# A change to a kernel

A Trainium2 kernel in raw Bass. Each change is traced through the code before it is run; then its result is given, and at the end why.

## The inputs

The reference program's inputs, by name, type and shape:

~~~text
x: float32 [1250, 1024]
src: int32 [21250]
dst: int32 [21250]
edge_weight: float32 [21250]
L0_gnn_bias: float32 [1024]
L1_gnn_rms_w: float32 [1024]
L1_gnn_W_down: float32 [1024, 256]
L1_gnn_Wl: float32 [256, 256]
L1_gnn_Wr: float32 [256, 256]
L1_gnn_att: float32 [4, 64]
L1_gnn_W_up: float32 [256, 1024]
L2_gnn_W: float32 [1024, 1024]
L2_gnn_b: float32 [1024]
L3_gnn_W_self0: float32 [1024, 1024]
L3_gnn_W_neigh0: float32 [1024, 1024]
L3_gnn_b0: float32 [1024]
L3_gnn_W_self1: float32 [1024, 1024]
L3_gnn_W_neigh1: float32 [1024, 1024]
L3_gnn_b1: float32 [1024]
~~~

## The kernel

This version passes the check below. Parts that the changes do not touch are left out, as marked.

~~~python
from contextlib import ExitStack
import concourse.bass as bass
from concourse import mybir
DT = mybir.dt
F32, F32R, I32 = DT.float32, DT.float32r, DT.int32
ALU = mybir.AluOpType
ACT = mybir.ActivationFunctionType
AX = mybir.AxisListType
P = 128
NODES, EDGES = 1250, 21250
FEAT, HID, HEADS = 1024, 256, 4
HEAD_DIM = HID // HEADS
BLOCKS = -(-NODES // P)
ROWS = BLOCKS * P
KB = FEAT // P
HALF = 512
PAIR = 2 * P
SUB = 63
SUBS = -(-NODES // SUB)
# ... lines 20 to 28 left out
CELL_COLS = CELL * BLOCKS
BATCH = 4
# ... lines 31 to 35 left out
KH = HID // P
# ... lines 37 to 44 left out
class Memory:
    def __init__(self, nc, ctx, stage):
        self.nc, self.ctx, self.stage, self.named, self.gathered = nc, ctx, stage, [], []
    def sb(self, name, shape, dtype=F32):
        return self.ctx.enter_context(self.nc.sbuf_tensor(f"{self.stage}_{name}", shape, dtype))
    def ps(self, name, shape):
        return self.ctx.enter_context(self.nc.psum_tensor(f"{self.stage}_{name}", shape, F32))
    def sem(self, name):
        self.named.append(self.ctx.enter_context(self.nc.semaphore(f"{self.stage}_{name}")))
        return self.named[-1]
    def sems(self, name, n=2):
        return [self.sem(f"{name}{i}") for i in range(n)]
# ... lines 57 to 59 left out
    def clear(self):
        numbers = sorted(sem.num for sem in self.named)
        ends = [n for n in numbers if n + 1 not in numbers]
        if self.gathered:
            low = min(sem.num for sem in self.gathered)
# ... lines 65 to 68 left out
def setup(nc, io, g):
    with ExitStack() as ctx:
# ... lines 71 to 97 left out
        ranges_loaded, att_loaded, made, ident_step = (
            m.sem(n) for n in "ranges_loaded att_loaded made ident_step".split())
        found_ready, found_turned, most_ready, most_turned = (
            m.sem(n) for n in "found_ready found_turned most_ready most_turned".split())
        one_ready = m.sem("one_ready")
# ... lines 103 to 251 left out
def build_graph(nc, g, edge_fields, wt_d):
# ... lines 253 to 255 left out
    with nc.Fori(0, rounds), ExitStack() as ctx:
# ... lines 257 to 269 left out
        counts = [m.sb(f"counts{s}", [CELL_COLS, BATCH * P]) for s in range(2)]
# ... lines 271 to 275 left out
        fields_here = m.sem("fields_here")
        m.gathered = [fields_here]
        key_made, part_made, weight_made, fields_turned, weight_turned, weight_kept = (
            m.sem(n) for n in "key_made part_made weight_made fields_turned weight_turned weight_kept".split())
        hot_ready, weighted_ready, counted, cells_done, counts_out, turned, added, weight_out = (
            m.sem(n) for n in "hot_ready weighted_ready counted cells_done counts_out turned added weight_out".split())
        degrees_summed, rooted, weight_stored, counts_stored = (
            m.sem(n) for n in "degrees_summed rooted weight_stored counts_stored".split())
# ... lines 284 to 309 left out
        def _(dve):
# ... lines 311 to 317 left out
            nc.vector.tensor_tensor(key[:, :], key[:, :], src_high[:, :], ALU.add).then_inc(key_made, 1)
# ... lines 319 to 325 left out
            def make_hot(b):
# ... lines 327 to 329 left out
                for hot, held, width in ((key_hot[s], edge_key, CELL_COLS), (src_hot[s], edge_src, P)):
                    wide = [P, 2 * BATCH, width]
                    last = nc.vector.tensor_tensor(
# ... lines 333 to 335 left out
            def add_counts(b):
                nodes = slice(b * BATCH * CELL, (b + 1) * BATCH * CELL)
                held = g["counts_t"][:, :, nodes]
                dve.wait_ge(turned, b + 1)
                nc.vector.tensor_tensor(held, turn_ps[b % 2][:, 0:BATCH * CELL_COLS].rearrange("p (n a) -> p a n", a=BLOCKS),
                                        held.bitcast(F32), ALU.add).then_inc(added, 1)
            def add_weights(b):
                held = g["weights_held"][0:CELL_COLS, b, :]
                dve.wait_ge(cells_done, b + 1)
                nc.vector.tensor_tensor(held, weight_ps[b % 2][:, :], held, ALU.add).then_inc(weight_out, 1)
# ... lines 346 to 356 left out
            dve.sem_inc(rooted, 1)
# ... lines 358 to 363 left out
        def _(act):
# ... lines 365 to 381 left out
            def take_counts(b):
                act.wait_ge(counted, b + 1)
                if b >= 2:
                    act.wait_ge(turned, b - 1)
                nc.scalar.activation(counts[b % 2][:, :], count_ps[b % 2][:, :], ACT.Copy).then_inc(counts_out, 1)
# ... lines 387 to 395 left out
        def _(pe):
# ... lines 397 to 406 left out
            def add_cells(b):
# ... lines 408 to 426 left out
                else:
                    pe.wait_ge(counted, b + 1)
                    pe.sem_inc(cells_done, 1)
            def turn_cells(b):
# ... lines 431 to 437 left out
                last.then_inc(turned, 1)
# ... lines 439 to 455 left out
def skewed(engine, early, late, weight=None):
# ... lines 457 to 469 left out
def unrolled(engine, parts, weights=None):
# ... lines 471 to 476 left out
    for tile in range(BLOCKS):
        for when, part in parts:
            ahead = tile + 1 if when == "early" else tile
            if ahead < BLOCKS:
                part(ahead, ahead % 2, ahead // 2 + 1)
def plain(engine, step):
# ... lines 483 to 490 left out
def rows(dram, tile):
    return dram[bass.ds(tile * P, P), :]
class Moves:
# ... lines 494 to 497 left out
    def load(self, name, dram, shape, dtype=F32):
        tiles = self.m.sb(name, [P, 2] + shape, dtype)
        ready, free = self.m.sems(f"{name}_ready"), self.m.sems(f"{name}_free")
        self.loads.append((dram, tiles, ready, free))
        return tiles, ready, free
    def store(self, name, dram):
        tiles = self.m.sb(name, [P, 2, FEAT])
        ready, stored = self.m.sems(f"{name}_ready"), self.m.sems(f"{name}_stored")
        self.store_of = (dram, tiles, ready, stored)
        return tiles, ready, stored
    def program(self, sp, weight):
        dram_out, out, ready_out, stored = self.store_of
        for u in range(2):
            sp.sem_inc(stored[u], 16)
        def load(tile, u, n):
            for dram, tiles, ready, free in self.loads:
# ... lines 514 to 517 left out
                sp.dma_start(dst.bitcast(F32), rows(dram, tile)).then_inc(ready[u], 16)
        def store(tile, u, n):
            sp.wait_ge(ready_out[u], n)
            sp.dma_start(rows(dram_out, tile), out[:, u, :]).then_inc(stored[u], 16)
# ... lines 522 to 524 left out
        with sp.Fori(1, BLOCKS // 2) as i:
            n = sp.snap(i + 1)
            before = sp.snap(i)
# ... lines 528 to 532 left out
        for u in range(2):
            sp.wait_ge(stored[u], 16 * (BLOCKS // 2 + 1))
class WeightSplit:
    SLOTS = 4
    def __init__(self, m, name, dram, width, blocks=KB, scale=None):
        self.dram, self.width, self.blocks, self.scale = dram, width, blocks, scale
        self.hi = m.sb(f"{name}_hi", [P, blocks, width], F32R)
        self.lo = m.sb(f"{name}_lo", [P, blocks, width], F32R)
        self.raw = m.sb(f"{name}_raw", [P, self.SLOTS, width])
        self.raw_ready = m.sems(f"{name}_raw_ready", self.SLOTS)
        self.raw_free = m.sem(f"{name}_raw_free")
        self.hi_ready = m.sem(f"{name}_hi_ready")
    def load(self, sp):
        for k in range(self.blocks):
            if k >= self.SLOTS:
                sp.wait_ge(self.raw_free, k - self.SLOTS + 1)
            sp.dma_start(self.raw[:, k % self.SLOTS, :], self.dram[k * P:(k + 1) * P, :])\
                .then_inc(self.raw_ready[k % self.SLOTS], 16)
    def high(self, act, nc, blocks=None):
        for k in blocks or range(self.blocks):
            act.wait_ge(self.raw_ready[k % self.SLOTS], 16 * (k // self.SLOTS + 1))
            scale = 1.0 if self.scale is None else self.scale[:, k:k + 1]
            nc.scalar.activation(self.hi[:, k, :], self.raw[:, k % self.SLOTS, :], ACT.Copy, scale=scale)\
                .then_inc(self.hi_ready, 1)
    def low(self, dve, nc):
        for k in range(self.blocks):
            dve.wait_ge(self.hi_ready, k + 1)
            scale = 1.0 if self.scale is None else self.scale[:, k:k + 1]
            nc.vector.scalar_tensor_tensor(out=self.lo[:, k, :], in0=self.raw[:, k % self.SLOTS, :], scalar=scale,
                                           in1=self.hi[:, k, :].bitcast(F32), op0=ALU.mult,
                                           op1=ALU.subtract).then_inc(self.raw_free, 1)
    def wait(self, pe, k):
        pe.wait_ge(self.raw_free, k + 1)
def product(nc, out, hi, lo, split, width=FEAT):
    step = min(width, HALF)
    for k in range(split.blocks):
        split.wait(nc.tensor, k)
# ... lines 570 to 575 left out
class Norm:
    def __init__(self, m):
# ... lines 578 to 580 left out
        self.var_ready, self.std_ready = m.sem("ln_var_ready"), m.sem("ln_std_ready")
# ... lines 582 to 595 left out
def dense_stage(nc, g, name, x_d, y_d, bias_d, weight_d, normed=False, parts_out=None):
    with ExitStack() as ctx:
# ... lines 598 to 600 left out
        x, x_ready, x_free = moves.load("x", x_d, [FEAT])
        if normed:
            added, added_ready, added_free = moves.load("added", x_d, [FEAT])
        y, y_ready, y_stored = moves.store("y", y_d)
# ... lines 605 to 610 left out
        bias_ready = m.sem("bias_ready")
        turned = m.sems("turned")
        if normed:
            moves.free_when(x, turned)
        hi_ready = m.sems("hi_ready")
        lo_ready = m.sems("lo_ready")
        multiplied = m.sems("multiplied")
        y_ps_free = m.sems("y_ps_free")
        hi_kept = m.sems("hi_kept")
# ... lines 620 to 625 left out
        def _(pe):
            for u in range(2):
                pe.sem_inc(multiplied[u], 1)
                pe.sem_inc(turned[u], 1)
            def turn(tile, u, n):
                pe.wait_ge(x_ready[u], times16(pe, n))
# ... lines 632 to 634 left out
                last.then_inc(turned[u], 1)
            def multiply(tile, u, n):
                pe.wait_ge(lo_ready[u], n)
                pe.wait_ge(y_ps_free[u], n)
                product(nc, y_ps[u], xt_hi[:, u], xt_lo[:, u], w).then_inc(multiplied[u], 1)
            skewed(pe, turn, multiply)
        @block.scalar
        def _(act):
            load_table(nc, g, ACT.Sqrt if norm else ACT.Copy)
            def early(tile, u, n):
                act.wait_ge(turned[u], plus(act, n, 1))
# ... lines 646 to 657 left out
        def _(dve):
            for u in range(2):
                dve.sem_inc(y_ps_free[u], 1)
                dve.sem_inc(added_free[u] if norm else x_free[u], 1)
            dve.wait_ge(bias_ready, 16)
            def early(tile, u, n):
                dve.wait_ge(hi_ready[u], n)
                nc.vector.tensor_tensor(xt_lo[:, u].rearrange("p b n -> p (b n)"), xt_ps[u][:, :],
                                        xt_hi[:, u].rearrange("p b n -> p (b n)").bitcast(F32),
                                        ALU.subtract).then_inc(lo_ready[u], 1)
                if parts_out:
                    dve.wait_ge(hi_kept[u], n)
                    nc.vector.tensor_tensor(parts_out[1][:, bass.ds(tile, 1), :], x[:, u, :],
                                            parts_out[0][:, bass.ds(tile, 1), :].bitcast(F32), ALU.subtract)\
                        .then_inc(x_free[u], 1)
            def late(tile, u, n):
                more, whole = plus(dve, n, 1), plus(dve, tile, 1)
                dve.wait_ge(y_stored[u], times16(dve, n))
                dve.wait_ge(multiplied[u], more)
                nc.vector.tensor_tensor(y[:, u, :], y_ps[u][:, :], bias[:, :], ALU.add)\
                    .then_inc(y_ps_free[u], 1)
                if norm:
# ... lines 680 to 684 left out
                    norm.program(dve, nc, y[:, u, :], y[:, u, :], whole).then_inc(y_ready[u], 1)
                else:
                    dve.drain()
                    dve.sem_inc(y_ready[u], 1)
            skewed(dve, early, late, lambda: w.low(dve, nc))
def project_stage(nc, g, x_d, rms_d, down_d, left_d, right_d, att_row_d, xl_d, xr_d, loop_d, best, summed):
    EARLY = BLOCKS - 2
    with ExitStack() as ctx:
# ... lines 693 to 717 left out
        s = {n: m.sem(n) for n in names.split()}
        x_ready = m.sems("x_ready", BLOCKS)
        xl_stored = m.sems("xl_stored")
        xr_stored = m.sems("xr_stored")
        block = m.block()
        @block.sync
        def _(sp):
            sp.dma_start(rms_w[:, :], rms_d).then_inc(s["rms_ready"], 16)
            for u in range(2):
                sp.sem_inc(xl_stored[u], 16)
                sp.sem_inc(xr_stored[u], 48)
                sp.dma_start(x[:, u, :], rows(x_d, u)).then_inc(x_ready[u], 16)
# ... lines 730 to 732 left out
            for tile in range(2, BLOCKS):
                sp.dma_start(x[:, tile, :], rows(x_d, tile)).then_inc(x_ready[tile], 16)
            sp.dma_start(att_row[:, :], att_row_d.partition_broadcast(P)).then_inc(s["att_ready"], 16)
            def store(tile):
                u = tile % 2
                sp.wait_ge(s["xl_ready"], tile + 1)
                sp.dma_start(rows(xl_d, tile), xl[:, u, :]).then_inc(xl_stored[u], 16)
                sp.wait_ge(s["xr_whole"], tile + 1)
                for d, part in zip(xr_d, xr):
                    sp.dma_start(rows(d, tile), part[:, u, :].bitcast(F32)).then_inc(xr_stored[u], 16)
                sp.dma_start(rows(loop_d, tile), loop_score[:, u, :]).then_inc(xr_stored[u], 16)
# ... lines 744 to 753 left out
            def stored(tiles):
                for u in range(2):
                    sp.wait_ge(xl_stored[u], 16 * (tiles // 2 + 1))
                    sp.wait_ge(xr_stored[u], 48 * (tiles // 2 + 1))
# ... lines 758 to 767 left out
        def _(pe):
            def turn(tile, u, n):
                pe.wait_ge(x_ready[tile], 16)
# ... lines 771 to 773 left out
                last.then_inc(s["turned"], 1)
            def multiply(tile, u, n):
                pe.wait_ge(s["lo_ready"], plus(pe, tile, 1))
                product(nc, down_ps, xt_hi, xt_lo, w, width=HID).then_inc(s["multiplied"], 1)
# ... lines 778 to 783 left out
            def multiply_down(tile, u, n):
# ... lines 785 to 788 left out
                product(nc, xr_ps, dt_hi, dt_lo, right, width=HID).then_inc(s["xl_whole"], 1)
# ... lines 790 to 792 left out
        def _(act):
# ... lines 794 to 798 left out
            def take_turned(tile, u, n):
                c = plus(act, tile, 1)
                act.wait_ge(x_ready[tile], 16)
                act.wait_ge(s["turned"], c)
# ... lines 803 to 823 left out
        def _(dve):
            dve.sem_inc(s["xr_ready"], 1)
            nc.vector.memset(best[:, :, :], 0.0)
            nc.vector.memset(summed[:, :, :, :], 1.0).then_inc(s["best_clear"], 1)
# ... lines 828 to 831 left out
            def take_turned(tile, u, n):
                dve.wait_ge(s["hi_ready"], plus(dve, tile, 1))
                nc.vector.tensor_tensor(xt_lo[:, :, :].rearrange("p b n -> p (b n)"), xt_ps[:, :],
                                        xt_hi[:, :, :].rearrange("p b n -> p (b n)").bitcast(F32),
                                        ALU.subtract).then_inc(s["lo_ready"], 1)
# ... lines 837 to 844 left out
            def take_down(tile, u, n):
                dve.wait_ge(s["dt_hi_ready"], plus(dve, tile, 1))
                nc.vector.tensor_tensor(dt_lo[:, :, :].rearrange("p b n -> p (b n)"), dt_ps[:, :],
                                        dt_hi[:, :, :].rearrange("p b n -> p (b n)").bitcast(F32),
                                        ALU.subtract).then_inc(s["dt_lo_ready"], 1)
            def take_xr(tile, u, n):
# ... lines 851 to 862 left out
                nc.vector.tensor_reduce(loop_score[:, u, :].rearrange("p (t k) -> p k t", t=2),
                                        loop_sum[:, :].rearrange("p (k t d) -> p k t d", k=KH, t=2),
                                        AX.X, ALU.add).then_inc(s["xr_whole"], 1)
            unrolled(dve, [("late", take_down), ("early", take_turned), ("late", take_xr),
                              ("early", scale_down)], split_low)
def attention_stage(nc, g, src_d, dst_d, xl_d, xr_d, best, summed, mixed_d):
# ... lines 869 to 871 left out
    with nc.Fori(0, rounds) as again, ExitStack() as ctx:
# ... lines 873 to 894 left out
        mixed = slots("mixed", [SUB, HID])
# ... lines 896 to 900 left out
        cleared, nothing_made, nothing_stored = (m.sem(n) for n in "cleared nothing_made nothing_stored".split())
        src_ready, dst_ready, dst_wide_ready, xr_ready = (
            m.sems(f"{n}_ready", k) for n, k in (("src", 3), ("dst", 3), ("dst_wide", 2), ("xr", 3)))
        got_ready = [m.sems(f"got_ready{s}_", PAIRS_HELD) for s in range(3)]
        m.gathered = [sem for slot in got_ready for sem in slot]
        hot_t_ready, message_ready, scaled_ready, bent_ready, bent_r_ready, scored, maxed = (
            m.sem(n) for n in "hot_t_ready message_ready scaled_ready bent_ready bent_r_ready scored maxed".split())
        shift_ready, shifted, clamp_ready, exp_ready, keep_ready, hot_ready = (
            m.sem(n) for n in "shift_ready shifted clamp_ready exp_ready keep_ready hot_ready".split())
        weighed, mixed_in, out_ready = (m.sem(n) for n in "weighed mixed_in out_ready".split())
        mixed_stored = m.sems("mixed_stored")
        block = m.block(gpsimd_works=True)
        @block.sync
        def _(sp):
# ... lines 915 to 937 left out
            def store(j):
                sp.wait_ge(out_ready, j + 1)
                sp.dma_start(mixed_d[j * SUB:(j + 1) * SUB, :], mixed[j % 2][:, :])\
                    .then_inc(mixed_stored[j % 2], 16)
# ... lines 942 to 945 left out
            sp.dma_start(mixed_d[SUB * SUBS:ROWS, :], nothing[:, :]).then_inc(nothing_stored, 16)
# ... lines 947 to 966 left out
        def _(pe):
# ... lines 968 to 988 left out
            def score(i):
# ... lines 990 to 995 left out
                nc.tensor.matmul(spread_ps[b][:, :, :], g["mask"][:, :],
                                 hot_t[j % 3][:, q * PAIR:(q + 1) * PAIR].unsqueeze(1)
                                 .to_broadcast([P, KH, PAIR]), start=True, stop=False, skip_group_check=True)
                pe.wait_ge(bent_ready, i + 1)
                for u in range(2):
                    for k in range(KH):
# ... lines 1002 to 1006 left out
                for k in range(KH):
                    last = nc.tensor.matmul(spread_ps[b][:, k, :], g["att_wide"][:, k, :],
                                            bent_r[c][:, k * PAIR:(k + 1) * PAIR], start=False,
                                            stop=(k == KH - 1), skip_group_check=True)
                last.then_inc(scored, 1)
            def take_shift(j):
# ... lines 1013 to 1017 left out
                for t in range(2):
                    last = nc.tensor.matmul(score_ps[j % 2][0:SUB, SUB_TILES, t * KH:(t + 1) * KH],
# ... lines 1020 to 1083 left out
        def _(dve):
# ... lines 1085 to 1110 left out
            def take_best(j):
# ... lines 1112 to 1120 left out
                nc.vector.tensor_tensor(fall[b][:, :], best[:, j, :], now, ALU.subtract)
                nc.vector.tensor_tensor(shift[b][:, :, :], now.unsqueeze(2).to_broadcast([P, KH, 2]),
                                        g["part_sign"][:, :].unsqueeze(1).to_broadcast([P, KH, 2]), ALU.mult)
                dve.drain()
                dve.sem_inc(shift_ready, 1)
# ... lines 1126 to 1149 left out
            def finish(j):
                b = j % 2
                whole = summed[:, j]
# ... lines 1153 to 1157 left out
                nc.vector.tensor_tensor(whole, mix_ps[b][:, :, :], whole, ALU.add)
                dve.drain()
                nc.vector.tensor_scalar(inverse[:, :], whole[:, :, HEAD_DIM], 1e-16, None, ALU.add)
# ... lines 1161 to 1165 left out
                nc.vector.tensor_tensor(mixed[b][:, :].rearrange("p (h d) -> p h d", h=HEADS), whole[:, :, 0:HEAD_DIM],
# ... lines 1167 to 1173 left out
                if q == 3 and 1 <= j <= SUBS:
                    clamp(j - 1)
                if 2 <= i < LAST + 2:
                    take_max(i - 2)
                if q == 0 and j + 1 < SUBS:
                    find_nodes(j + 1)
                if q == 1 and 1 <= j <= SUBS:
                    take_best(j - 1)
                if q == 2 and 1 <= j <= SUBS:
                    find_edges(j - 1)
                if q == 3 and 1 <= j <= SUBS:
                    weigh(j - 1, 0)
                if q == 4 and 1 <= j <= SUBS:
                    weigh(j - 1, 1)
                if q == 1 and j >= 2:
                    finish(j - 2)
UP, GCN, SELF, HIDDEN, LAST_KIND = "up", "gcn", "self", "hidden", "last"
def layers_stage(nc, g, io, mixed_d, x1_d, x2_d, x3_d, self_d, hidden_d, out_d):
# ... lines 1192 to 1206 stand in the diff
                  if kind in (HIDDEN, LAST_KIND) or (kind in (GCN, SELF) and t == 0)]
    def aggregates(n):
        return n < len(UNITS) and UNITS[n][0] in AGGREGATES
    def side_number(n):
        return max(i for i, first in enumerate(SIDE_UNITS) if first <= n)
    with ExitStack() as ctx:
        m = Memory(nc, ctx, "layers")
        parts = [m.sb(f"parts_{x}", [P, BLOCKS, FEAT], F32R) for x in ("hi", "lo")]
        w_hi = m.sb("w_hi", [P, KB, FEAT], F32R)
        w_lo = m.sb("w_lo", [P, KB, FEAT], F32R)
        raw = m.sb("raw", [P, RAWS, FEAT])
# ... lines 1218 to 1225 stand in the diff
        norm = Norm(m)
# ... lines 1227 to 1237 stand in the diff
        scaled_ready, part_hi_ready, parts_whole = (
            m.sem(n) for n in "scaled_ready part_hi_ready parts_whole".split())
        def turned_tiles(n):
            kind, t = UNITS[n]
            if kind == UP:
                return [tile[:, t % 2 * KH:(t % 2 + 1) * KH, :] for tile in (turned_hi[0], turned_lo[0])]
# ... lines 1244 to 1277 stand in the diff
                if before:
                    sp.wait_ge(side_free, before)
# ... lines 1280 to 1317 stand in the diff
                kind, t = UNITS[n]
                before = AGGREGATE_UNITS.index(n)
                if kind == GCN:
                    pe.wait_ge(loop_added, t + 1)
                else:
                    pe.wait_ge(counts_ready, 16 * (before + 1))
                if before:
                    pe.wait_ge(mean_ready, before)
                tiles_made = BLOCKS * (before // BLOCKS + 1)
                order = [(k, part) for k in range(BLOCKS) for part in parts]
                for i, (k, part) in enumerate(order):
                    if t == 0 and part is parts[0] and k in (0, BLOCKS - 1):
                        pe.wait_ge(parts_whole, tiles_made - (1 if k == 0 else 0))
                    for a in (0, HALF):
                        last = nc.tensor.matmul(sum_ps[:, a:a + HALF], counts[:, k, :], part[:, k, a:a + HALF],
                                                start=(i == 0), stop=(i == len(order) - 1))
                last.then_inc(summed, 1)
            def turn(n):
                kind, t = UNITS[n]
                blocks = KH if kind == UP else KB
                if n:
                    pe.wait_ge(lo_ready, n)
                if kind in AGGREGATES:
# ... lines 1341 to 1348 stand in the diff
                for k in range(blocks):
                    last = nc.tensor.transpose(turn_ps[:, k * P:(k + 1) * P], rows_in[:, k * P:(k + 1) * P],
                                               g["ident"][:, :])
                last.then_inc(turned, 1)
            def multiply(n):
                kind, t = UNITS[n]
                s = n // BLOCKS
                _, begin, end = WEIGHTS[s]
                hi, lo = turned_tiles(n)
                pe.wait_ge(lo_ready, n + 1)
                if n >= 2:
                    pe.wait_ge(y_ps_free, n - 1)
                for k in range(end - begin):
                    if t == 0:
                        pe.wait_ge(raw_free, FIRST_RAW[s] + k + 1)
                    for p, (rows_in, w) in enumerate(((hi, w_hi), (hi, w_lo), (lo, w_hi))):
                        for a in (0, HALF):
                            last = nc.tensor.matmul(y_ps[n % 2][:, a:a + HALF], rows_in[:, k, :],
# ... lines 1367 to 1371 left out
            def prepare(n):
                if aggregates(n):
                    add_up(n)
                elif n < len(UNITS):
                    turn(n)
            prepare(0)
            for n in range(len(UNITS)):
                if aggregates(n):
                    turn(n)
                if n != BLOCKS - 1:
                    prepare(n + 1)
                multiply(n)
                if n == BLOCKS - 1:
                    prepare(n + 1)
        def wait_weight_free(engine, s, k):
            if s == 0:
                return
            begin_before, end_before = WEIGHTS[s - 1][1:]
            slot = WEIGHTS[s][1] + k
            if slot < begin_before:
                return
            if slot == end_before - 1:
                engine.wait_ge(multiplied, s * BLOCKS)
            else:
                done = sum(end - begin - 1 for _, begin, end in WEIGHTS[:s - 1])
                engine.wait_ge(w_free, done + slot - begin_before + 1)
# ... lines 1398 to 1405 stand in the diff
                    nc.scalar.activation(w_hi[:, WEIGHTS[s][1] + k, :], raw[:, r % RAWS, :], ACT.Copy)\
                        .then_inc(w_hi_ready, 1)
            def take_turned(n):
                kind, t = UNITS[n]
                hi, _ = turned_tiles(n)
                act.wait_ge(turned, n + 1)
                before = n if kind in AGGREGATES else n - 1
                if before > 0:
                    act.wait_ge(multiplied, before)
                width = KH * P if kind == UP else KB * P
                nc.scalar.activation(hi.rearrange("p b n -> p (b n)"), turn_ps[:, 0:width], ACT.Copy)\
                    .then_inc(hi_ready, 1)
                if kind == SELF:
                    nc.scalar.activation(parts[0][:, t, :], x[:, x_slot(n), :], ACT.Copy).then_inc(part_hi_ready, 1)
            def take_mean(n):
                kind, t = UNITS[n]
                act.wait_ge(summed, AGGREGATE_UNITS.index(n) + 1)
                act.wait_ge(turned, n)
                nc.scalar.activation(plain[:, :], sum_ps[:, :], ACT.Copy,
                                     scale=g["root" if kind == GCN else "inverse"][:, t:t + 1]).then_inc(mean_ready, 1)
            def prepare(n):
                if aggregates(n):
                    take_mean(n)
                elif n < len(UNITS):
                    take_turned(n)
            def scale_rows(n):
                act.wait_ge(y_ready, n + 1)
                if n >= 1:
                    act.wait_ge(parts_whole, n)
                nc.scalar.activation(plain[:, :], y[:, n % 2, :], ACT.Copy, scale=g["root"][:, n:n + 1])\
                    .then_inc(scaled_ready, 1)
                act.wait_ge(scaled_ready, n + 1)
                nc.scalar.activation(parts[0][:, n, :], plain[:, :], ACT.Copy).then_inc(part_hi_ready, 1)
            high(0)
            prepare(0)
            for n, (kind, t) in enumerate(UNITS):
                last, s = t == BLOCKS - 1, n // BLOCKS
                if aggregates(n):
                    take_turned(n)
                if n != BLOCKS - 1:
                    prepare(n + 1)
                if last and 0 < s < len(KINDS) - 1:
                    high(s + 1)
                if kind in NORMED:
# ... lines 1450 to 1465 stand in the diff
                kind, t = UNITS[n]
                hi, lo = turned_tiles(n)
                width = KH * P if kind == UP else KB * P
                dve.wait_ge(hi_ready, n + 1)
                nc.vector.tensor_tensor(lo.rearrange("p b n -> p (b n)"), turn_ps[:, 0:width],
                                        hi.rearrange("p b n -> p (b n)").bitcast(F32), ALU.subtract)\
                    .then_inc(lo_ready, 1)
                if kind == SELF:
                    whole = BLOCKS * (1 + [s for s, k in enumerate(KINDS) if k == SELF].index(n // BLOCKS)) + t
                    dve.wait_ge(part_hi_ready, whole + 1)
                    nc.vector.tensor_tensor(parts[1][:, t, :], x[:, x_slot(n), :], parts[0][:, t, :].bitcast(F32),
                                            ALU.subtract).then_inc(parts_whole, 1)
                    dve.wait_ge(parts_whole, whole + 1)
                    dve.sem_inc(x_free[x_slot(n)], 1)
            def add_loops(n):
                _, t = UNITS[n]
                dve.wait_ge(counts_ready, 16 * (AGGREGATE_UNITS.index(n) + 1))
                nc.vector.tensor_tensor(counts[:, t, :], counts[:, t, :].bitcast(F32), g["ident"][:, :], ALU.add)\
                    .then_inc(loop_added, 1)
            def late(n):
# ... lines 1486 to 1500 stand in the diff
                    nc.vector.tensor_tensor(out, product, side[:, :], ALU.add).then_inc(y_ps_free, 1)
                    dve.drain()
# ... lines 1503 to 1515 stand in the diff
                elif kind == HIDDEN:
                    nc.vector.tensor_scalar(out, out, 0.0, None, ALU.max).then_inc(y_ready, 1)
                else:
                    norm.program(dve, nc, out, out, NORMED_UNITS.index(n) + 1).then_inc(y_ready, 1)
            low(0)
            take_turned(0)
            for n, (kind, t) in enumerate(UNITS):
                last, s = t == BLOCKS - 1, n // BLOCKS
                if aggregates(n):
                    take_turned(n)
                if n + 1 < len(UNITS) and not aggregates(n + 1):
                    take_turned(n + 1)
                if n + 2 < len(UNITS) and UNITS[n + 2][0] == GCN and n + 2 != BLOCKS + 1:
                    add_loops(n + 2)
                if last and 0 < s < len(KINDS) - 1:
# ... lines 1531 to 1537 stand in the diff
        return nc.dram_tensor(name, shape, F32, kind="Internal").ap()
    x1_d, x2_d, x3_d = (dram(f"x{n}_d", [ROWS, FEAT]) for n in (1, 2, 3))
    self_d, hidden_d = dram("self_d", [ROWS, FEAT]), dram("hidden_d", [ROWS, FEAT])
    xl_d, mixed_d = dram("xl_d", [ROWS, HID]), dram("mixed_d", [ROWS, HID])
    xr_d = [dram(f"xr_{x}_d", [ROWS, HID]) for x in ("hi", "lo")]
    loop_d = dram("loop_d", [ROWS, HEADS])
    wt_d = dram("wt_d", [WEIGHT_BATCHES * BATCH * CELL, ROWS])
    with ExitStack() as ctx:
        m = Memory(nc, ctx, "all")
        g = {
            "ident": m.sb("ident", [P, P]),
            "ident_r": m.sb("ident_r", [P, P], F32R),
            "eps": m.sb("eps", [P, 1]),
            "rms_eps": m.sb("rms_eps", [P, 1]),
            "one": m.sb("one", [P, 1]),
            "table_loaded": m.sb("table_loaded", [P, 1]),
            "degree": m.sb("degree", [P, BLOCKS]),
            "root": m.sb("root", [P, BLOCKS]),
            "inverse": m.sb("inverse", [P, BLOCKS]),
            "counts_d": dram("counts_d", [ROWS, BLOCKS * P]),
            "own_loaded": m.sem("own_loaded"),
        }
        with ExitStack() as edges:
            m = Memory(nc, edges, "edges")
            g |= {
# ... lines 1563 to 1566 left out
                "att_wide": m.sb("att_wide", [P, KH, P], F32R),
                "att_pick": m.sb("att_pick", [P, KH, HEADS]),
# ... lines 1569 to 1579 left out
            dense_stage(nc, g, "first", io["x"], x1_d, io["L0_gnn_bias"], weight_d=wt_d[:, 0:FEAT], normed=True)
            with ExitStack() as inner:
                m = Memory(nc, inner, "heads")
                best = m.sb("best", [P, SUBS, KH])
                summed = m.sb("summed", [SUB, SUBS, HEADS, HEAD_DIM + 1])
                project_stage(nc, g, x1_d, io["rms_cols"], io["L1_gnn_W_down"], io["L1_gnn_Wl"],
                              io["L1_gnn_Wr"], io["L1_gnn_att"], xl_d, xr_d, loop_d, best, summed)
                attention_stage(nc, g, io["src_held"], io["dst_held"], xl_d, xr_d, best, summed, mixed_d)
        layers_stage(nc, g, io, mixed_d, x1_d, x2_d, x3_d, self_d, hidden_d, out)
def kernel(**inputs):
# ... lines 1590 to 1600 left out
    arrays = {
        "x": np.concatenate([np.asarray(inputs["x"]), np.zeros((ROWS - NODES, FEAT), np.float32)]),
# ... lines 1603 to 1617 left out
    out = nc.dram_tensor("out", (ROWS, FEAT), F32, kind="ExternalOutput").ap()
# ... lines 1619 to 1621 left out
~~~

## The check

Each version is built for the chip and then run in the instruction-level simulator with its race detector on. The run must end, and the outputs must be finite and agree with the reference within bounds. A version can fail by a data race, a semaphore race, a deadlock, NaN or inf, wrong values, a read of memory that it has not written, or a refusal by the build. The simulator fills memory that was never written with NaN and refuses most reads of bytes that still belong to an earlier tile.

## Change 1, to the kernel above

~~~diff
--- before.py
+++ after.py
@@ -1192,15 +1192,14 @@
     KINDS = (UP, GCN, SELF, HIDDEN, SELF, LAST_KIND)
     AGGREGATES, NORMED = (GCN, HIDDEN, LAST_KIND), (UP, GCN, LAST_KIND)
     UNITS = [(kind, t) for kind in KINDS for t in range(BLOCKS)]
-    RAWS = 3
+    RAWS, MIXED_SLOTS, UP_SLOTS, SPLIT_EARLY = 3, BLOCKS // KH, 3, KB - KH
     WEIGHTS = [(io["L1_gnn_W_up"], KB - KH, KB)] + [(io[name], 0, KB) for name in (
         "L2_gnn_W", "L3_gnn_W_self0", "L3_gnn_W_neigh0", "L3_gnn_W_self1", "L3_gnn_W_neigh1")]
     FIRST_RAW = [sum(end - begin for _, begin, end in WEIGHTS[:s]) for s in range(len(WEIGHTS) + 1)]
-    LOADED_X = (x1_d, x2_d, x3_d, None, hidden_d, x3_d)
     STORED = (x2_d, x3_d, self_d, hidden_d, self_d, out_d)
-    X_MADE_BY = (None, 0, 1, None, 3, 1)
     BIASES = (None, io["L2_gnn_b"], io["L3_gnn_b0"], None, io["L3_gnn_b1"], None)
-    X_UNITS = [n for n, (kind, t) in enumerate(UNITS) if LOADED_X[n // BLOCKS] is not None]
+    SELF_UNITS = [n for n, (kind, t) in enumerate(UNITS) if kind == SELF]
+    REST_UNITS = [n for n, (kind, t) in enumerate(UNITS) if kind in (GCN, LAST_KIND)]
     AGGREGATE_UNITS = [n for n, (kind, t) in enumerate(UNITS) if kind in AGGREGATES]
     NORMED_UNITS = [n for n, (kind, t) in enumerate(UNITS) if kind in NORMED]
     SIDE_UNITS = [n for n, (kind, t) in enumerate(UNITS)
@@ -1218,8 +1217,10 @@
         x = m.sb("x", [P, 2, FEAT])
         y = m.sb("y", [P, 2, FEAT])
         side = m.sb("side", [P, FEAT])
+        rest = m.sb("rest", [P, FEAT])
         counts = m.sb("counts", [P, BLOCKS, P], F32R)
-        mixed = m.sb("mixed", [P, 2, HID])
+        mixed = [counts[:, KH * i:KH * (i + 1), :].rearrange("p b n -> p (b n)").bitcast(F32)
+                 for i in range(MIXED_SLOTS)]
         turned_hi = [m.sb(f"turned_hi{s}", [P, KB, P], F32R) for s in range(2)]
         turned_lo = [m.sb(f"turned_lo{s}", [P, KB, P], F32R) for s in range(2)]
         plain = m.sb("plain", [P, FEAT])
@@ -1227,11 +1228,12 @@
         sum_ps = m.ps("sum_ps", [P, FEAT])
         turn_ps = m.ps("turn_ps", [P, KB * P])
         y_ps = [m.ps(f"y_ps{s}", [P, FEAT]) for s in range(2)]
-        x_ready, x_free, y_stored, mixed_ready = (m.sems(n) for n in "x_ready x_free y_stored mixed_ready".split())
-        raw_ready = m.sems("raw_ready", RAWS)
-        m.gathered = raw_ready
-        side_ready, counts_ready, side_free, loop_added, raw_free = (
-            m.sem(n) for n in "side_ready counts_ready side_free loop_added raw_free".split())
+        x_ready, x_free, up_stored = (m.sems(n) for n in "x_ready x_free up_stored".split())
+        mixed_ready, up_ready = m.sems("mixed_ready", MIXED_SLOTS), m.sems("up_ready", UP_SLOTS)
+        raw_ready, y_stored = m.sems("raw_ready", RAWS), m.sems("y_stored")
+        m.gathered = raw_ready + y_stored
+        rest_ready, rest_free, up_free, side_ready, counts_ready, side_free, loop_added, raw_free = (
+            m.sem(n) for n in "rest_ready rest_free up_free side_ready counts_ready side_free loop_added raw_free".split())
         w_hi_ready, w_free, turned, hi_ready, lo_ready, summed, mean_ready, multiplied, y_ps_free, y_ready = (
             m.sem(n) for n in "w_hi_ready w_free turned hi_ready lo_ready summed mean_ready multiplied y_ps_free "
             "y_ready".split())
@@ -1244,34 +1246,52 @@
             s = 1 if kind == SELF and n % 2 == 0 else 0
             return turned_hi[s][:, :, :], turned_lo[s][:, :, :]
         def x_slot(n):
-            return X_UNITS.index(n) % 2
+            return n % 2
         def x_loaded(n):
-            return 16 * (X_UNITS.index(n) // 2 + 1)
+            return 16 * (SELF_UNITS.index(n) // 2 + 1)
+        def up_tile(t):
+            return (x[:, 0, :], x[:, 1, :], rest[:, :])[t % UP_SLOTS]
+        def stored(engine, n):
+            if n < BLOCKS:
+                engine.wait_ge(up_stored[n % 2], 16 * (n // 2 + 1))
+            else:
+                engine.wait_ge(y_stored[n % 2], 16 * ((n - BLOCKS) // 2 + 1))
         block = m.block(gpsimd_works=True)
         @block.sync
         def _(sp):
-            def stored(n):
-                sp.wait_ge(y_stored[n % 2], 16 * (n // 2 + 1))
-            def load_first(n):
-                kind, t = UNITS[n]
-                if kind in AGGREGATES:
-                    before = AGGREGATE_UNITS.index(n)
-                    if before:
-                        sp.wait_ge(summed, before)
-                    sp.dma_start(counts[:, :, :].rearrange("p b n -> p (b n)").bitcast(F32), rows(g["counts_d"], t))\
-                        .then_inc(counts_ready, 16)
-                if kind == UP:
-                    if t >= 2:
-                        sp.wait_ge(turned, n - 1)
-                    sp.dma_start(mixed[:, t % 2, :], rows(mixed_d, t)).then_inc(mixed_ready[t % 2], 16)
-                if n in X_UNITS:
-                    before = X_UNITS.index(n)
-                    if before >= 2:
-                        sp.wait_ge(x_free[before % 2], before // 2)
-                    made_by = X_MADE_BY[n // BLOCKS]
-                    if made_by is not None:
-                        stored(made_by * BLOCKS + t)
-                    sp.dma_start(x[:, x_slot(n), :], rows(LOADED_X[n // BLOCKS], t)).then_inc(x_ready[x_slot(n)], 16)
+            def load_mixed(t):
+                if t >= MIXED_SLOTS:
+                    sp.wait_ge(turned, t - MIXED_SLOTS + 1)
+                sp.dma_start(mixed[t % MIXED_SLOTS], rows(mixed_d, t)).then_inc(mixed_ready[t % MIXED_SLOTS], 16)
+            def load_up(t):
+                if t >= UP_SLOTS:
+                    sp.wait_ge(up_free, t - UP_SLOTS + 1)
+                sp.dma_start(up_tile(t), rows(x1_d, t)).then_inc(up_ready[t % UP_SLOTS], 16)
+            def load_counts(n):
+                before = AGGREGATE_UNITS.index(n)
+                if before:
+                    sp.wait_ge(summed, before)
+                else:
+                    sp.wait_ge(turned, BLOCKS)
+                sp.dma_start(counts[:, :, :].rearrange("p b n -> p (b n)").bitcast(F32),
+                             rows(g["counts_d"], UNITS[n][1])).then_inc(counts_ready, 16)
+            def load_x(n):
+                before, t = SELF_UNITS.index(n), UNITS[n][1]
+                if before >= 2:
+                    sp.wait_ge(x_free[n % 2], before // 2)
+                else:
+                    sp.wait_ge(up_free, BLOCKS)
+                stored(sp, (n // BLOCKS - 1) * BLOCKS + t)
+                sp.dma_start(x[:, x_slot(n), :], rows(STORED[n // BLOCKS - 1], t)).then_inc(x_ready[x_slot(n)], 16)
+            def load_rest(n):
+                before, t = REST_UNITS.index(n), UNITS[n][1]
+                if before:
+                    sp.wait_ge(rest_free, before)
+                else:
+                    sp.wait_ge(up_free, BLOCKS)
+                made_by = 0 if UNITS[n][0] == GCN else 1
+                stored(sp, made_by * BLOCKS + t)
+                sp.dma_start(rest[:, :], rows(STORED[made_by], t)).then_inc(rest_ready, 16)
             def load_side(n):
                 kind, t = UNITS[n]
                 before = SIDE_UNITS.index(n)
@@ -1280,38 +1300,79 @@
                 if kind in (GCN, SELF):
                     sp.dma_start(side[:, :], BIASES[n // BLOCKS].partition_broadcast(P)).then_inc(side_ready, 16)
                 else:
-                    stored((n // BLOCKS - 1) * BLOCKS + t)
+                    stored(sp, (n // BLOCKS - 1) * BLOCKS + t)
                     sp.dma_start(side[:, :], rows(self_d, t)).then_inc(side_ready, 16)
-            load_first(0)
-            load_first(1)
+            for t in range(UP_SLOTS):
+                load_mixed(t)
+                load_up(t)
+            for t in range(UP_SLOTS, MIXED_SLOTS):
+                load_mixed(t)
             load_side(BLOCKS)
-            for n, (kind, t) in enumerate(UNITS):
-                if n + 2 < len(UNITS):
-                    load_first(n + 2)
-                sp.wait_ge(y_ready, n + 1)
-                sp.dma_start(rows(STORED[n // BLOCKS], t), y[:, n % 2, :]).then_inc(y_stored[n % 2], 16)
-                if n + 1 in SIDE_UNITS and n + 1 > BLOCKS:
+            for t in range(BLOCKS):
+                if t + MIXED_SLOTS < BLOCKS:
+                    load_mixed(t + MIXED_SLOTS)
+                if t == BLOCKS - 2:
+                    load_counts(BLOCKS)
+                sp.wait_ge(y_ready, t + 1)
+                sp.dma_start(rows(x2_d, t), y[:, t % 2, :]).then_inc(up_stored[t % 2], 16)
+                if t + UP_SLOTS < BLOCKS:
+                    load_up(t + UP_SLOTS)
+            load_rest(BLOCKS)
+            load_counts(BLOCKS + 1)
+            for n in range(BLOCKS, len(UNITS)):
+                if aggregates(n + 2) and UNITS[n + 2][1]:
+                    load_counts(n + 2)
+                for ahead in (n + 2, n + BLOCKS - 2):
+                    if ahead in SELF_UNITS and (ahead == n + 2) == (UNITS[ahead][1] >= 2):
+                        load_x(ahead)
+                if aggregates(n + BLOCKS // 2) and UNITS[n + BLOCKS // 2][1] == 0:
+                    load_counts(n + BLOCKS // 2)
+                if n + 1 in REST_UNITS:
+                    load_rest(n + 1)
+                if n + 1 in SIDE_UNITS:
                     load_side(n + 1)
-            for s in range(2):
-                sp.wait_ge(y_stored[s], 16 * (len(UNITS) // 2))
         @block.gpsimd
         def _(pool):
-            def load_raw(s):
-                for k in range(WEIGHTS[s][2] - WEIGHTS[s][1]):
-                    r = FIRST_RAW[s] + k
-                    if r >= RAWS:
-                        pool.wait_ge(raw_free, r - RAWS + 1)
-                    pool.dma_start(raw[:, r % RAWS, :], WEIGHTS[s][0][k * P:(k + 1) * P, :])\
-                        .then_inc(raw_ready[r % RAWS], 16)
-                    if r == RAWS + KH - 1:
-                        scaled_low()
-            def scaled_low():
-                for t in range(BLOCKS):
-                    pool.wait_ge(part_hi_ready, t + 1)
-                    nc.gpsimd.tensor_tensor(parts[1][:, t, :], plain[:, :], parts[0][:, t, :].bitcast(F32),
-                                            ALU.subtract).then_inc(parts_whole, 1)
-            for s in range(len(WEIGHTS)):
-                load_raw(s)
+            def load_raw(s, k):
+                r = FIRST_RAW[s] + k
+                if r >= RAWS:
+                    pool.wait_ge(raw_free, r - RAWS + 1)
+                pool.dma_start(raw[:, r % RAWS, :], WEIGHTS[s][0][k * P:(k + 1) * P, :])\
+                    .then_inc(raw_ready[r % RAWS], 16)
+            def scaled_low(t):
+                pool.wait_ge(part_hi_ready, t + 1)
+                nc.gpsimd.tensor_tensor(parts[1][:, t, :], plain[:, :], parts[0][:, t, :].bitcast(F32),
+                                        ALU.subtract).then_inc(parts_whole, 1)
+            def weight_low(k):
+                r = FIRST_RAW[1] + k
+                pool.wait_ge(w_hi_ready, r + 1)
+                nc.gpsimd.tensor_tensor(w_lo[:, k, :], raw[:, r % RAWS, :], w_hi[:, k, :].bitcast(F32),
+                                        ALU.subtract).then_inc(raw_free, 1)
+            def store(n):
+                pool.wait_ge(y_ready, n + 1)
+                pool.dma_start(rows(STORED[n // BLOCKS], UNITS[n][1]), y[:, n % 2, :]).then_inc(y_stored[n % 2], 16)
+            for k in range(KH):
+                load_raw(0, k)
+            for k in range(RAWS):
+                load_raw(1, k)
+            for t in range(BLOCKS):
+                scaled_low(t)
+                if 1 <= t <= SPLIT_EARLY:
+                    weight_low(t - 1)
+                    if t - 1 + RAWS < KB:
+                        load_raw(1, t - 1 + RAWS)
+            for s in range(1, len(KINDS)):
+                if s + 1 < len(KINDS):
+                    for k in range(RAWS):
+                        load_raw(s + 1, k)
+                for t in range(BLOCKS - 1):
+                    store(s * BLOCKS + t)
+                if s + 1 < len(KINDS):
+                    for k in range(RAWS, KB):
+                        load_raw(s + 1, k)
+                store(s * BLOCKS + BLOCKS - 1)
+            for n in range(2):
+                pool.wait_ge(y_stored[n], 16 * ((len(UNITS) - BLOCKS) // 2))
         @block.tensor
         def _(pe):
             def add_up(n):
@@ -1341,8 +1402,8 @@
                     pe.wait_ge(mean_ready, AGGREGATE_UNITS.index(n) + 1)
                     rows_in = plain
                 elif kind == UP:
-                    pe.wait_ge(mixed_ready[t % 2], 16 * (t // 2 + 1))
-                    rows_in = mixed[:, t % 2, :]
+                    pe.wait_ge(mixed_ready[t % MIXED_SLOTS], 16 * (t // MIXED_SLOTS + 1))
+                    rows_in = mixed[t % MIXED_SLOTS]
                 else:
                     pe.wait_ge(x_ready[x_slot(n)], x_loaded(n))
                     rows_in = x[:, x_slot(n), :]
@@ -1398,8 +1459,8 @@
         @block.scalar
         def _(act):
             load_table(nc, g, ACT.Sqrt)
-            def high(s):
-                for k in range(WEIGHTS[s][2] - WEIGHTS[s][1]):
+            def high(s, blocks=None):
+                for k in blocks or range(WEIGHTS[s][2] - WEIGHTS[s][1]):
                     r = FIRST_RAW[s] + k
                     act.wait_ge(raw_ready[r % RAWS], 16 * (r // RAWS + 1))
                     wait_weight_free(act, s, k)
@@ -1450,16 +1511,20 @@
                     norm.root(act, nc, g, NORMED_UNITS.index(n) + 1)
                 if kind == UP:
                     scale_rows(n)
+                    if t < SPLIT_EARLY:
+                        high(1, [t])
                 if n == BLOCKS - 1:
-                    high(1)
+                    high(1, range(SPLIT_EARLY, KB))
                     prepare(n + 1)
         @block.vector
         def _(dve):
-            def low(s):
-                for k in range(WEIGHTS[s][2] - WEIGHTS[s][1]):
+            def low(s, blocks=None):
+                for k in blocks or range(WEIGHTS[s][2] - WEIGHTS[s][1]):
                     r = FIRST_RAW[s] + k
                     slot = WEIGHTS[s][1] + k
                     dve.wait_ge(w_hi_ready, r + 1)
+                    if s == 1:
+                        dve.wait_ge(raw_free, r)
                     nc.vector.tensor_tensor(w_lo[:, slot, :], raw[:, r % RAWS, :], w_hi[:, slot, :].bitcast(F32),
                                             ALU.subtract).then_inc(raw_free, 1)
             def take_turned(n):
@@ -1486,15 +1551,15 @@
                 kind, t = UNITS[n]
                 out, product = y[:, n % 2, :], y_ps[n % 2][:, :]
                 if n >= 2:
-                    dve.wait_ge(y_stored[n % 2], 16 * (n // 2))
+                    stored(dve, n - 2)
                     if n - 2 < BLOCKS:
                         dve.wait_ge(scaled_ready, n - 1)
                 if kind == UP:
-                    dve.wait_ge(x_ready[x_slot(n)], x_loaded(n))
+                    dve.wait_ge(up_ready[t % UP_SLOTS], 16 * (t // UP_SLOTS + 1))
                     dve.wait_ge(multiplied, n + 1)
-                    nc.vector.tensor_tensor(out, product, x[:, x_slot(n), :], ALU.add).then_inc(y_ps_free, 1)
+                    nc.vector.tensor_tensor(out, product, up_tile(t), ALU.add).then_inc(y_ps_free, 1)
                     dve.drain()
-                    dve.sem_inc(x_free[x_slot(n)], 1)
+                    dve.sem_inc(up_free, 1)
                 else:
                     dve.wait_ge(side_ready, 16 * (side_number(n) + 1))
                     dve.wait_ge(multiplied, n + 1)
@@ -1503,13 +1568,13 @@
                     if kind in (HIDDEN, LAST_KIND) or t == BLOCKS - 1:
                         dve.sem_inc(side_free, 1)
                 if kind == GCN:
-                    dve.wait_ge(x_ready[x_slot(n)], x_loaded(n))
-                    nc.vector.scalar_tensor_tensor(out=out, in0=out, scalar=0.0, in1=x[:, x_slot(n), :], op0=ALU.max,
-                                                   op1=ALU.add).then_inc(x_free[x_slot(n)], 1)
+                    dve.wait_ge(rest_ready, 16 * (REST_UNITS.index(n) + 1))
+                    nc.vector.scalar_tensor_tensor(out=out, in0=out, scalar=0.0, in1=rest[:, :], op0=ALU.max,
+                                                   op1=ALU.add).then_inc(rest_free, 1)
                     dve.drain()
                 if kind == LAST_KIND:
-                    dve.wait_ge(x_ready[x_slot(n)], x_loaded(n))
-                    nc.vector.tensor_tensor(out, out, x[:, x_slot(n), :], ALU.add).then_inc(x_free[x_slot(n)], 1)
+                    dve.wait_ge(rest_ready, 16 * (REST_UNITS.index(n) + 1))
+                    nc.vector.tensor_tensor(out, out, rest[:, :], ALU.add).then_inc(rest_free, 1)
                     dve.drain()
                 if kind == SELF:
                     dve.sem_inc(y_ready, 1)
@@ -1531,7 +1596,7 @@
                     low(s + 1)
                 late(n)
                 if n == BLOCKS - 1:
-                    low(1)
+                    low(1, range(SPLIT_EARLY, KB))
                     add_loops(BLOCKS + 1)
 def graph_layers(nc, io, out):
     def dram(name, shape):
~~~

### Trace

1. Hunks in order.
   - Constants: `MIXED_SLOTS = BLOCKS // KH`, `UP_SLOTS` 3, `SPLIT_EARLY = KB - KH`. `X_UNITS` is replaced by `SELF_UNITS` and `REST_UNITS`, which leave out the UP units.
   - Buffers: new `rest`; `mixed` becomes five views of `counts`.
   - Semaphores: `up_stored`, `up_ready`, `rest_ready`, `rest_free`, `up_free` are new; `y_stored` joins `m.gathered`.
   - SP: loads are reordered, and it stores only UP units.
   - Pool: part of the weight-1 split, plus stores of units 10 to 59.
   - PE reads the new mixed slots.
   - ACT and DVE: weight 1 is split early, and waits are renamed.
   - Numbers: BLOCKS 10, KB 8, KH 2, so MIXED_SLOTS 5, SPLIT_EARLY 6, 60 units.

2. Does SBUF still hold it? Bytes per partition: parts 81920, w_hi and w_lo 65536, raw 12288, x and y 16384, side and rest 8192, counts 5120, turned 16384, plain 4096. That makes 209920. The "all" tensors add 1160 before padding, giving 211080. The Trainium skill's SBUF page gives 224 KiB less 16 KiB of scratch, about 212992, which leaves roughly 1.9 KB. Norm's tensors are in left-out lines. Growth is 4096 - 2048 = 2048 bytes. No overflow shows in print.

3. Can a count load overwrite mixed rows that are still needed? View i is `counts[:, 2i:2i+2, :]`, 256 contiguous columns, which equals HID; slots 0 to 4 cover all ten blocks. `load_mixed(5)` waits `turned` 1 and `load_mixed(9)` waits `turned` 5, so the old occupant has been transposed. `load_counts(10)` takes `sp.wait_ge(turned, BLOCKS)`: all ten transposes have read. PE waits `mixed_ready[t % 5]` at 16, then 32, matching the loads. The views are bitcast to F32, as the fp32 transpose needs.

4. Does that `turned` 10 wait, placed before SP's `y_ready` 9 wait, form a cycle? PE turns unit 9 in its n=8 trip, needing `lo_ready` 9 and mixed row 9. Row 9 was issued at SP t=4. `lo_ready` 9 is DVE `take_turned(8)`, issued before `late(7)`. DVE at n=8 runs `add_loops(10)` before `late(8)` and needs `counts_ready` 16, which SP issues before waiting for `late(8)`. No back edge.

5. UP tiles rotate through x0, x1, rest. `load_up(3)` waits `up_free` 1, incremented after `late(0)`'s drain. `up_ready[t % 3]` counts 16, 32, 48, and slot 0 reaches 64 at t=9, matching `t // 3 + 1`. `load_rest(10)`, `load_x(20)` and `load_x(21)` all wait `up_free` 10, so no UP read remains on those three tiles.

6. Is the Pool split ordered with raw slots and old weights? FIRST_RAW[1] is 2. Pool issues r=2 freely, r=3 after `raw_free` 1, r=4 after 2. ACT `high(1,[0])` waits `raw_ready[2]` 16; Pool `weight_low(0)` waits `w_hi_ready` 3 and makes `raw_free` 3; then r=5 waits 3. At t=5, `weight_low(4)` makes 7 and r=9 waits 7. At t=6, `weight_low(5)` makes 8 and nothing more is loaded. UP weights occupy slots 6 and 7, so slots 0 to 5 have no earlier reader; `if slot < begin_before: return` states that. For k=6 ACT waits `w_free` 1, for k=7 `multiplied` 10.

7. Two engines now increment `raw_free`; can a wait be met by the wrong one? DVE makes 1 and 2. Pool has waited for 2 before its first increment and makes 3 to 8. DVE then runs `dve.wait_ge(raw_free, r)` with r=8 and 9. Each handover is a wait on the exact total, so order is unique. PE's waits up to 10 at unit 10 are met once w_lo is written, since each increment is on the producing instruction.

8. Pool's two subtractions per trip read and write the same partitions, so the GPSIMD page's warning about another core's partitions does not apply. All operands are SBUF with the same fp32/F32R pairing that `scaled_low` already used. `plain` is rewritten only after `parts_whole` n. Does ACT starve? `high(1,[3])` needs r=5, from Pool t=1, which needs `part_hi_ready` 2 and `w_hi_ready` 3, both already given by ACT.

9. Transition at unit 9. ACT: `high(1, 6..7)` needs `multiplied` 10, then `take_mean(10)`. PE: `multiply(9)`, then `add_up(10)`, which needs `loop_added` 1 and `parts_whole` 10. SP loads rest 10, then counts 11 after `summed` 1. DVE: `late(9)`, `low`, `add_loops(11)` on `counts_ready` 32. Every edge points backwards.

10. Stores on Pool against raw loads. For s=1, r=10, 11, 12 wait `raw_free` 8, 9, 10, all from weight 1. Stores 10 to 18 follow, then r=13 waits 11, from DVE `low(2)` at n=19. That `low(2)` precedes `late(19)`, and store 19 comes after the raw loads, so they agree. `late(19)` needs only store 17. The later stages repeat this: for s=3, r=26 waits 24, and `low(3)` has reached 26.

11. SP steady state. n=10: counts 12 on `summed` 2, then rest 11 on `rest_free` 1. PE sums unit 11 before `multiply(10)`, so DVE's `add_loops(12)` gets its counts before `late(10)`. n=12: `load_x(20)` waits `y_stored[0]` 16, store 10; the inputs of `late(10)` are already issued. n=20: `load_x(22)` waits `x_free[0]` 1, from `take_turned(20)`. n=25: counts 30 on `summed` 10. n=29: counts 31 on `summed` 11, reached by PE before `multiply(29)`; then side 30 on `side_free` 2. n=32: `load_x(40)` waits `x_free[0]` 5 and store 30, before side 33, which only `late(33)` wants. n=45: counts 50. n=49: rest 50 on `rest_free` 10. n=58: `aggregates(60)` is false by its length guard.

12. Sources and slots: SELF reads STORED[1] x3_d and STORED[3] hidden_d; GCN reads x2_d; LAST reads x3_d. These equal the removed table. `n % 2` gives the SELF index parity, since 20 and 40 start at even indices. self_d row t is rewritten by store 40+t only after `late(30+t)` consumed its load.

13. y reuse: `stored(dve, 8)` waits `up_stored[0]` 80; `stored(dve, 10)` waits `y_stored[0]` 16. Each next store follows a wait on the previous one, so two DMAs never share a count in flight. The DMA page asks for the full count, and every wait is a multiple of 16. Removed SP end waits: DVE takes the last UP stores at units 10 and 11, Pool takes 16*25 on both `y_stored`. Gathered semaphores are created adjacently; the body of `clear` is left out.

14. Weighing: no fault was found. The riskiest new access is the count load over the mixed views, closed by `sp.wait_ge(turned, BLOCKS)`; next is the shared `raw_free`, closed by `dve.wait_ge(raw_free, r)`. The remaining risk is the unseen `clear` and Norm's bytes. The forecast is that the version passes.

Verdict before the run: it passes the check (chance of passing: 87 in 100).

### Result

The version passed the check. It also gave the right result on a Trainium2 chip.

## Why change 1 passed

A near version deadlocked:

~~~text
DeadlockException: Deadlock detected!
simulate(): machine quiescent with 9 timeline(s) still parked — deadlock:
  Core 0: DVE waits for SP, SP waits for DVE.
  The program has branches, so an instruction said to be still to come may never run.
  Core 0: DVE is stuck at I-14700 (TensorTensor, kernel.py:1547): layers_counts_ready (Sem110) is 0 and must be >= 16. SP I-9091 (DMACopy, kernel.py:1276) would add 16, but comes 1 instruction after I-9089, where SP is stuck; 29 more instructions would add to it.
[cut]
~~~

From that version to this one:

~~~diff
--- before.py
+++ after.py
@@ -1312,14 +1312,15 @@
                 if t + MIXED_SLOTS < BLOCKS:
                     load_mixed(t + MIXED_SLOTS)
+                if t == BLOCKS - 2:
+                    load_counts(BLOCKS)
                 sp.wait_ge(y_ready, t + 1)
                 sp.dma_start(rows(x2_d, t), y[:, t % 2, :]).then_inc(up_stored[t % 2], 16)
                 if t + UP_SLOTS < BLOCKS:
                     load_up(t + UP_SLOTS)
-                if t == BLOCKS - 2:
-                    load_counts(BLOCKS)
             load_rest(BLOCKS)
+            load_counts(BLOCKS + 1)
             for n in range(BLOCKS, len(UNITS)):
-                if aggregates(n + 1) and UNITS[n + 1][1]:
-                    load_counts(n + 1)
+                if aggregates(n + 2) and UNITS[n + 2][1]:
+                    load_counts(n + 2)
                 for ahead in (n + 2, n + BLOCKS - 2):
                     if ahead in SELF_UNITS and (ahead == n + 2) == (UNITS[ahead][1] >= 2):
~~~

The easiest place to break is the order of SP's count loads against DVE. In trip n=8 DVE runs `add_loops(n + 2)`, unit 10, before `late(8)`. It waits `counts_ready` 16, and only `late(8)` brings `y_ready` to 9. Here `load_counts(BLOCKS)` stands before `sp.wait_ge(y_ready, t + 1)` in the trip t == BLOCKS - 2, so the load leaves first. Its own wait, `turned` 10, does not need `late(8)`.

The near version put that load after the `y_ready` wait and the store. DVE is stuck at I-14700 with `layers_counts_ready` 0, below 16. The load I-9091 lies behind I-9089, where SP is stuck. The shown part does not print SP's wait; `y_ready` 9 is likely. The message and the code decide this: each queue stops at its unmet wait.

The `n + 2` edit prevents a second cycle, not run. With `n + 1`, SP trip 10 would load counts 11 and then wait `rest_free` 1 in `load_rest(11)`. That increment comes from `late(10)`, while DVE would be waiting in `add_loops(12)` for counts due in SP trip 11. Now `load_counts(12)` precedes that wait, and its `summed` 2 comes from PE before `multiply(10)`. The load of counts 11 moves ahead of the loop.

The trace in hindsight. Step 4 decided it: `add_loops(10)` runs before `late(8)`, and SP issues the counts before waiting for it. Step 11 closed the second cycle, `add_loops(12)` against `rest_free` 1. Step 14 called the counts load over the mixed views riskiest; the near run failed on that load's place in SP's queue, which step 4 had closed. Steps 2 and 13 rested on left-out lines, Norm's tensors and the body of `clear`. The build and the check settle both for this version, and the chip run gave the right result.

To carry over. When loads and stores are reordered on one queue, check for each load whether its consumer waits for it before producing what an earlier wait on that queue needs; do this at stage changes and for each look-ahead distance.
